# A change to a kernel

A Trainium2 kernel in raw Bass. Each change is traced through the code before it is run; then its result is given, and at the end why.

## The inputs

The reference program's inputs, by name, type and shape:

~~~text
x: float32 [16, 128, 256]
ctx_2048: float32 [16, 128, 256]
pos_BxS2: int32 [16, 128]
itok_BxS_4096_4607: int32 [16, 128]
L0_ffn_w1: float32 [1024, 256]
L0_ffn_w2: float32 [256, 1024]
L1_xattn_Wq: float32 [2048, 256]
L1_xattn_Wk: float32 [512, 256]
L1_xattn_Wv: float32 [512, 256]
L1_xattn_Wo: float32 [256, 2048]
L1_xattn_q_norm_w: float32 [128]
L1_xattn_k_norm_w: float32 [128]
L1_ffn_w1: float32 [704, 256]
L1_ffn_w2: float32 [704, 256]
L1_ffn_w3: float32 [256, 704]
~~~

## The kernel

This version passes the check below. Parts that the changes do not touch are left out, as marked.

~~~python
from contextlib import ExitStack
import concourse.bass as bass
from concourse import mybir
F32 = mybir.dt.float32
F16 = mybir.dt.float16
BF16 = mybir.dt.bfloat16
I32 = mybir.dt.int32
ALU = mybir.AluOpType
ACT = mybir.ActivationFunctionType
AX = mybir.AxisListType
P = 128
BATCHES = 16
D = 256
# ... lines 14 to 21 left out
    def __init__(self, i, per, off, total, before=0, first=0):
        self.i, self.per, self.off, self.total = i, per, off, total
        self.before, self.first = before, first
# ... lines 25 to 41 left out
def wait(eng, sem, value):
    if isinstance(value, Count):
        assert value.least > 0, (sem, value.least)
        eng.wait_ge(sem, value.value)
    elif value > 0:
        eng.wait_ge(sem, value)
def wait_alone(core, eng, *signals):
    assert all(value.least > 0 for _, value in signals if isinstance(value, Count)), signals
    signals = [(sem, eng.to_reg(value.value) if isinstance(value, Count) else value) for sem, value in signals]
    if any(not isinstance(value, int) for _, value in signals):
        eng.wait_ge(core.consts_ready, 1)
    for sem, value in signals:
        if not isinstance(value, int) or value > 0:
            eng.wait_ge(sem, value)
def units(eng, total, per, lag, body, before=0, peeled=None):
# ... lines 57 to 65 left out
class Core:
    def __init__(self, nc, ctx):
        self.nc, self.ctx = nc, ctx
        self.psum = ctx.enter_context(nc.psum_tensor("psum", [P, 8, 512], F32))
# ... lines 70 to 72 left out
        self.part_done = self.sem("part_done")
    def sb(self, name, shape, dt=F32):
        return self.ctx.enter_context(self.nc.sbuf_tensor(name, shape, dt))
    def local(self, name, shape, dt=F32):
        rows, *free = shape
        size = 1
        for n in free:
            size *= n
        words = -(-size * {F32: 4, I32: 4, F16: 2, BF16: 2}[dt] // 4)
        at, self.used = self.used, self.used + words
        assert self.used <= ARENA, (name, self.used)
        got = self.arena[0:rows, at:at + words]
        if dt != F32:
            got = got.bitcast(dt)
        names = " ".join(f"d{k}" for k in range(len(free)))
        if len(free) > 1:
            got = got.rearrange(f"p ({names}) -> p {names}", **{f"d{k}": n for k, n in enumerate(free)})
        return got
    def new_part(self):
        self.used = 0
    def sem(self, name):
        return self.ctx.enter_context(self.nc.semaphore(name))
    def bank(self, n, dt=F32):
        b = self.psum[:, n, :]
        return b if dt == F32 else b.bitcast(dt)
def end_part(core, n):
    def barrier(eng):
        eng.drain().then_inc(core.part_done, 1)
        eng.wait_ge(core.part_done, 5 * (n + 1))
    return barrier
def constants(core):
    c = core
    c.ident = c.sb("ident", [P, P])
    c.ident_h = c.sb("ident_h", [P, P], F16)
    c.ones_h = c.sb("ones_h", [P, P], F16)
    c.minus_off = c.sb("minus_off", [P, P], F16)
    c.same_head = c.sb("same_head", [P, P])
    c.low_half = c.sb("low_half", [P, 1])
    c.high_half = c.sb("high_half", [P, 1])
    c.minus_half = c.sb("minus_half", [P, 16])
    c.ones = c.sb("ones", [P, P])
    c.consts_ready = c.sem("consts_ready")
    step = c.sem("consts_step")
    def pool(eng):
        eng.memset(c.ident[:, :], 0.0).then_inc(step, 1)
        eng.memset(c.same_head[:, :], 1.0).then_inc(step, 1)
        eng.memset(c.minus_half[:, :], -0.5).then_inc(step, 1)
        eng.memset(c.ones[:, :], 1.0).then_inc(step, 1)
        eng.memset(c.ones_h[:, :], 1.0).then_inc(step, 1)
        eng.memset(c.minus_off[:, :], -OFFSET / P).then_inc(step, 1)
        eng.wait_ge(step, 6)
        eng.affine_select(out=c.ident[:, :], in_=c.ident[:, :], compare_op=ALU.not_equal, fill=1.0,
                          base=0, pattern=[[-1, P]], channel_multiplier=1).then_inc(step, 1)
        same = c.same_head[:, :].rearrange("p (h d) -> p h d", d=16)
        eng.affine_select(out=same, in_=same, compare_op=ALU.is_ge, fill=0.0, base=0,
                          pattern=[[-16, 8], [0, 16]], channel_multiplier=1).then_inc(step, 1)
        eng.wait_ge(step, 8)
        eng.affine_select(out=same, in_=same, compare_op=ALU.is_ge, fill=0.0, base=15,
                          pattern=[[16, 8], [0, 16]], channel_multiplier=-1).then_inc(step, 1)
        eng.wait_ge(step, 9)
        eng.tensor_copy(c.ident_h[:, :], c.ident[:, :]).then_inc(step, 1)
        even = c.same_head[:, :].rearrange("p (h d) -> p h d", d=32)
        eng.tensor_tensor(c.low_half[:, :], even[:, 0, 0:1], even[:, 1, 0:1], ALU.add).then_inc(step, 1)
        eng.wait_ge(step, 11)
        eng.tensor_tensor(c.high_half[:, :], even[:, 2, 0:1], even[:, 3, 0:1], ALU.add).then_inc(step, 1)
        eng.wait_ge(step, 12)
        eng.tensor_tensor(c.low_half[:, :], c.low_half[:, :], c.high_half[:, :], ALU.add).then_inc(step, 1)
        eng.wait_ge(step, 13)
        eng.tensor_scalar(c.high_half[:, :], c.low_half[:, :], -1.0, 1.0, ALU.mult, ALU.add)\
           .then_inc(c.consts_ready, 1)
    return pool
def part_a(core, x_in, ctx_in):
    c, nc = core, core.nc
    HEADS, HD = 8, 16
    TINY = 1e-24
# ... lines 148 to 156 stand in the diff
    eps = c.local("eps_a", [P, 1])
    log_var = c.local("log_var_a", [P, 1])
# ... lines 159 to 177 stand in the diff
    LEN_BANK, VT_BANK = c.bank(6), c.bank(7)
    UNITS = (0, 2, 1, 3)
    v_rows = lambda b: v_t[:, b % SLOTS, :, :, 0:HD]
    def values_of(b, k, h):
        m = k * HEADS // 2 + h // 2
        both = v_t[:, b % SLOTS, m, :, :].rearrange("p s d -> p (s d)")
        return both[:, 32 * (h % 2):32 * (h % 2) + 32]
    def batch(s, lag):
        b = s - lag
        return b if 0 <= b < BATCHES else None
    def sync(eng):
        def load(b):
            n = b % SLOTS
            wait(eng, S["unit"], b - SLOTS + 1)
            wait(eng, S["vt"], b - SLOTS + 1)
            eng.dma_start(c.x_rows[:, b, :], x_in[b, :, :]).then_inc(loaded[n], 16)
            eng.dma_start(yc[:, n, 1, :], ctx_in[b, :, :]).then_inc(loaded[n], 16)
        for b in range(AHEAD):
            load(b)
        for s in range(STEPS):
# ... lines 198 to 220 stand in the diff
        eng.memset(v_t[:, :, :, :, :], 0.0).then_inc(S["consts"], 1)
        eng.wait_ge(S["consts"], 2)
        eng.memset(ones_at[:, 0, 0:HD], 1.0).then_inc(S["consts"], 1)
        eng.memset(ones_at[:, 1, HD:2 * HD], 1.0).then_inc(S["consts"], 1)
        for s in range(STEPS):
            b = batch(s, ROWS)
            if b is not None:
                both = yc[:, b % SLOTS, :, :].rearrange("p a n -> p (a n)")
                eng.wait_ge(S["y"], b + 1)
                wait(eng, S["sums"], b - 1)
# ... lines 231 to 246 stand in the diff
            if b is not None:
                eng.wait_ge(S["ratio"], b + 1)
                eng.tensor_tensor(c.x_rows[:, b, :], c.x_rows[:, b, :], ratio[:, b % 2, :], ALU.add)\
# ... lines 250 to 256 stand in the diff
            eng.activation(probs[:, m, :, :, :].rearrange("p a b n -> p (a b n)"),
                           score_banks(m).rearrange("p a n -> p (a n)"), ACT.Exp, scale=5.0).then_inc(S["exps"], 1)
        for s in range(STEPS):
            main, ahead = batch(s, MAIN), batch(s, MAIN - 1)
            if main is not None:
                exponential(main, 2)
            b = batch(s, ROWS)
            if b is not None:
                eng.wait_ge(S["stats"], 2 * (b + 1))
                wait(eng, S["rstd"], 2 * b)
                eng.activation(log_var[:, :], mv[:, b % 2, 1:2], ACT.Ln, bias=eps[:, :]).then_inc(S["rstd"], 1)
                eng.wait_ge(S["rstd"], 2 * b + 1)
                wait(eng, S["y"], b)
                eng.activation(rstd[:, :], log_var[:, :], ACT.Exp, scale=-0.5).then_inc(S["rstd"], 1)
            if main is not None:
                exponential(main, 3)
            b = batch(s, UNIT)
            if b is not None:
                p = b % 2
                eng.wait_ge(S["clipped"], b + 1)
                eng.activation(length[:, p, :], length[:, p, :], ACT.Ln, scale=LIFT).then_inc(S["rlen"], 1)
                eng.wait_ge(S["rlen"], 2 * b + 1)
                eng.activation(LEN_BANK, length[:, p, :], ACT.Exp, scale=-0.5).then_inc(S["rlen"], 1)
            if ahead is not None:
# ... lines 281 to 287 stand in the diff
                b = done
                eng.wait_ge(S["values"], 2 * (b + 1))
                wait(eng, S["ratio"], b - 1)
                eng.reciprocal(inverse[:, b % 2, :], value_bank(b)[:, D:2 * D]).then_inc(S["inverse"], 1)
            if unit is not None:
                b = unit
                eng.wait_ge(S["sums"], b + 1)
                wait(eng, S["rlen"], 2 * (b - 1))
                eng.tensor_scalar(length[:, b % 2, :], LEN_BANK, TINY, None, ALU.max).then_inc(S["clipped"], 1)
            if done is not None:
                b = done
                eng.wait_ge(S["inverse"], b + 1)
                wait(eng, S["out"], b - 1)
                eng.tensor_tensor(ratio[:, b % 2, :], value_bank(b)[:, 0:D], inverse[:, b % 2, :], ALU.mult)\
                   .then_inc(S["ratio"], 1)
            b = batch(s, ROWS)
            if b is not None:
                eng.wait_ge(S["rstd"], 2 * (b + 1))
                wait(eng, S["unit"], b - SLOTS + 1)
                wait(eng, S["sq"], b - SLOTS + 1)
                eng.tensor_scalar(yc[:, b % SLOTS, 0, :], c.x_rows[:, b, :], mv[:, b % 2, 0:1], rstd[:, :],
                                  ALU.subtract, ALU.mult).then_inc(S["y"], 1)
            if unit is not None:
                b = unit
                eng.wait_ge(S["vt"], b + 1)
                wait(eng, S["values"], 2 * (b - SLOTS + 1))
                wait(eng, S["ctx"], 2 * (b - SLOTS + 1))
# ... lines 315 to 324 stand in the diff
                wait(eng, S["stats"], 2 * (b - 1))
                eng.bn_stats(stats[:, b % 2, :], c.x_rows[:, b, :]).then_inc(S["stats"], 1)
                eng.wait_ge(S["stats"], 2 * b + 1)
                wait(eng, S["y"], b - 1)
                wait(eng, S["rstd"], 2 * (b - 1))
# ... lines 330 to 344 stand in the diff
            eng.wait_ge(S["exps"], 4 * b + 2 * half + 2)
            if half == 0:
                eng.wait_ge(S["v"], b + 1)
                wait(eng, S["ratio"], b - 1)
            for k in range(2):
                for kind in range(2):
                    for m in (2 * half, 2 * half + 1):
                        for j in range(2):
                            h = 4 * j + UNITS[m]
                            r = 32 * (h // 2)
                            w = values_of(b, k, h) if kind == 0 else ones_at[:, half, :]
                            mm = eng.matmul(value_bank(b)[r:r + 32, D * kind:D * kind + D], w, probs[:, m, j, k, :],
                                            start=(half == 0 and k == 0 and kind == 0), stop=(half == 1 and k == 1 and kind == 1))
            mm.then_inc(S["values"], 1)
        for s in range(STEPS):
            main, ahead, b = batch(s, MAIN), batch(s, MAIN - 1), batch(s, UNIT)
            if main is not None:
                scores(main, 2)
            if b is not None:
                n = b % SLOTS
                eng.wait_ge(loaded[n], 32 * (b // SLOTS + 1))
                wait(eng, S["v"], b)
                for k in range(2):
                    t = eng.transpose(VT_BANK[:, P * k:P * k + P], yc[:, n, 1, P * k:P * k + P], c.ident[:, :])
                t.then_inc(S["vt"], 1)
                eng.wait_ge(S["sq"], b + 1)
                wait(eng, S["unit"], b)
                eng.matmul(LEN_BANK, c.same_head[:, :], sq[:, b % 2, :], start=True, stop=True)\
                   .then_inc(S["sums"], 1)
            if main is not None:
                scores(main, 3)
                values(main, 0)
            if ahead is not None:
                scores(ahead, 0)
                scores(ahead, 1)
            if main is not None:
                values(main, 1)
    return sync, pool, scalar, vector, tensor
class Ternary:
    def __init__(self, core, name, dram, k):
        self.name, self.dram, self.k = name, dram, k
        self.outs, self.ins = dram.shape
        self.blocks, self.chunks = -(-self.outs // P), -(-self.ins // P)
        self.t = core.sb("t_" + name, [P, self.chunks, self.blocks * P], F16)
        self.colsum = core.sb("cs_" + name, [P, self.outs], F16)
        self.mean = None
def prepare_ternary(core, drams):
    c = core
    M = [Ternary(c, name, dram, k) for k, (name, dram) in enumerate(drams)]
    c.ternary = {m.name: m for m in M}
    colsum = c.local("colsum_w", [P, len(M)])
    c.w_mean = c.sb("w_mean", [P, len(M)])
    per = c.local("per_w", [P, len(M)])
    for m in M:
        m.mean = c.w_mean[:, m.k:m.k + 1]
    raw = [c.local("raw_" + m.name, [P, m.blocks, m.ins]) for m in M]
    q = [c.local("q_" + m.name, [P, m.blocks, m.ins], F16) for m in M]
    loaded = [c.sem(f"w_loaded{m.k}") for m in M]
    S = {n: c.sem("w_" + n) for n in ("padded", "sums", "total", "mean", "per", "scaled", "clipped", "quant",
                                      "turned", "evicted", "summed", "colsum")}
    GROUPS = [(m, k, range(a, min(a + 8, m.blocks))) for m in M for k in range(m.chunks)
              for a in range(0, m.blocks, 8)]
    BANKS = 3
    PIECES = [(m, a, min(a + 512, m.outs)) for m in M for a in range(0, m.outs, 512)]
    FINISHED = {m.name: max(n for n, g in enumerate(GROUPS) if g[0] is m) + 1 for m in M}
# ... lines 410 to 418 left out
    def pool(eng):
        for m, r in zip(M, raw):
            eng.wait_ge(S["per"], m.k + 1)
            arrived(eng, m)
            eng.tensor_scalar(r[:, :, :], r[:, :, :], per[:, m.k:m.k + 1], ROUND, ALU.mult, ALU.add)\
               .then_inc(S["scaled"], 1)
    def vector(eng):
# ... lines 426 to 429 left out
        for m, r in zip(M, raw):
            arrived(eng, m)
            eng.tensor_reduce(colsum[:, m.k:m.k + 1], r[:, :, :], AX.XY, ALU.add, apply_absolute_value=True)\
               .then_inc(S["sums"], 1)
        eng.wait_ge(S["total"], 1)
        for m in M:
            eng.tensor_scalar(m.mean, c.bank(7)[:, m.k:m.k + 1], 1.0 / (m.outs * m.ins), 1e-5, ALU.mult, ALU.max)\
# ... lines 437 to 440 left out
        for m, r in zip(M, raw):
            eng.wait_ge(S["scaled"], m.k + 1)
            eng.tensor_scalar(r[:, :, :], r[:, :, :], ROUND - 1.0, ROUND + 1.0, ALU.max, ALU.min)\
               .then_inc(S["clipped"], 1)
        for n, (m, k, blocks) in enumerate(GROUPS):
            w = min(P, m.ins - k * P)
            eng.wait_ge(S["turned"], n + 1)
            eng.tensor_copy(m.t[0:w, k, blocks[0] * P:(blocks[-1] + 1) * P],
                            c.bank(n % BANKS, F16)[0:w, 0:len(blocks) * P]).then_inc(S["evicted"], 1)
    def scalar(eng):
        for m, r, t in zip(M, raw, q):
            eng.wait_ge(S["clipped"], m.k + 1)
            eng.activation(t[:, :, :], r[:, :, :], ACT.Copy, bias=-ROUND).then_inc(S["quant"], 1)
        for n, (m, a, z) in enumerate(PIECES):
            eng.wait_ge(S["summed"], n + 1)
            eng.activation(m.colsum[:, a:z], c.bank(n % BANKS)[:, 0:z - a], ACT.Copy).then_inc(S["colsum"], 1)
    def tensor(eng):
        eng.wait_ge(c.consts_ready, 1)
        eng.wait_ge(S["sums"], len(M))
        eng.matmul(c.bank(7)[:, 0:len(M)], c.ones[:, :], colsum[:, :], start=True, stop=True)\
           .then_inc(S["total"], 1)
        for n, (m, k, blocks) in enumerate(GROUPS):
# ... lines 463 to 466 left out
            for j, blk in enumerate(blocks):
                t = eng.transpose(c.bank(n % BANKS, F16)[0:w, P * j:P * j + P], q[m.k][:, blk, k * P:k * P + w],
                                  c.ident_h[:, :])
            t.then_inc(S["turned"], 1)
        for n, (m, a, z) in enumerate(PIECES):
# ... lines 472 to 474 left out
            for k in range(m.chunks):
                w = min(P, m.ins - k * P)
                mm = eng.matmul(c.bank(n % BANKS)[:, 0:z - a], c.ones_h[0:w, :], m.t[0:w, k, a:z],
                                start=(k == 0), stop=(k == m.chunks - 1))
            mm.then_inc(S["summed"], 1)
    return sync, pool, scalar, vector, tensor
def ffn_signals(c):
    S = {n: c.sem(f"ffn_{n}") for n in (
        "guards", "stats", "mean", "yc", "mx1", "mx2", "g", "inv", "a", "am", "ram", "mul", "dq", "q1", "q2",
        "wide", "gelu", "act", "ss2", "narrow", "out")}
    c.ffn_reached = {**{n: 0 for n in S}, "turned": 0, **{("turned2", p): 0 for p in range(3)}}
    turned1 = [c.sem(f"ffn_turned1{p}") for p in range(2)]
    turned2 = [c.sem(f"ffn_turned2{p}") for p in range(3)]
    return S, turned1, turned2, c.sem("ffn_kept")
def part_ffn(core, name, up, gate, down, x_dram):
# ... lines 490 to 496 left out
    ROWS, SMALL, INNER, DOWN, LAST = 1, 2, 4, 9, 10
    STEPS = N + LAST
    SLOTS = 6
    yc = c.local("yc_" + name, [P, 2, D])
# ... lines 501 to 503 left out
    q1 = c.local("q1_" + name, [P, 2, D], F16)
    q2 = c.local("q2_" + name, [P, 2, CHUNKS2 * P], F16)
    q1_t = c.local("q1t_" + name, [P, 2, 2, P], F16)
    q2_t = c.local("q2t_" + name, [P, 3, CHUNKS2, P], F16)
    stats = c.local("stats_" + name, [P, 2, 6])
    mv = c.local("mv_" + name, [P, SLOTS, 2])
    minus_mean = c.local("mm_" + name, [P, SLOTS, 1])
    small = {n: c.local(f"{n}_{name}", [P, SLOTS, 2]) for n in ("v", "g", "inv", "mx", "a", "am", "ram", "mul", "dq")}
    dq_gate = c.local("dqg_" + name, [P, SLOTS, 1])
    worth = c.local("worth_" + name, [P, 3])
    guard = c.local("guard_" + name, [P, 2, 2])
    S, turned1, turned2, kept = c.ffn_signals
# ... lines 516 to 519 left out
    c.ffn_reached = {n: base[n] + by for n, by in (
        ("guards", 2 + 3 if gate is None else 3 + 4 + (CHUNKS2 * P > WIDE)), ("turned", 16 * (N // 2)),
        *((("turned2", p), 16 * len(range(p, N, 3))) for p in range(3)),
        ("stats", N), ("mean", 3 * N), ("yc", N), ("mx1", N), ("mx2", N), ("q1", N), ("q2", N), ("wide", N),
# ... lines 524 to 526 left out
    HALF = WIDE // 2
    down_bank = lambda t: c.bank(t % 2)[:, 0:D]
# ... lines 529 to 537 left out
    def pair(s, lag):
# ... lines 539 to 542 left out
        return j % SLOTS, slice(0 if first else 1, 2 if second else 1)
    def pairs_before(s, lag):
        return sum(pair(n, lag) is not None for n in range(s))
    def sync(eng):
        for s in range(STEPS + 1):
# ... lines 548 to 559 left out
            t = tile(s, LAST)
# ... lines 561 to 565 left out
    def pool(eng):
        if gate is None:
            eng.memset(guard[:, 0, 0:1], 1e-24 / D * LN_EPS).then_inc(S["guards"], 1)
# ... lines 569 to 577 left out
        for s in range(STEPS + 1):
            at = pair(s, ROWS)
            if at:
                slot, cols = at
                eng.wait_ge(S["g"], base["g"] + pairs_before(s, ROWS) + 1)
# ... lines 583 to 585 left out
            if t is not None:
# ... lines 587 to 589 left out
                eng.tensor_scalar(q1[:, t % 2, :], yc[:, t % 2, :], small["mul"][:, t % SLOTS, 0:1], OFFSET,
                                  ALU.mult, ALU.add).then_inc(S["q1"], 1)
            t = tile(s, SMALL + K)
            if t is not None:
# ... lines 594 to 596 left out
                eng.tensor_scalar(q2[:, t % 2, 0:WIDE], act2[:, t % 4, :], small["mul"][:, (t + K) % SLOTS, 1:2], OFFSET,
                                  ALU.mult, ALU.add).then_inc(S["q2"], 1)
    def scalar(eng):
        def centre(t):
# ... lines 601 to 604 left out
            eng.activation(yc[:, t % 2, :], c.x_rows[:, t, :], ACT.Identity, bias=minus_mean[:, t % SLOTS, :])\
               .then_inc(S["yc"], 1)
        def square(t):
            eng.wait_ge(S["act"], base["act"] + t + 1)
            eng.wait_ge(S["ss2"], base["ss2"] + t)
            eng.activation(junk[:, :], act2[:, t % 4, :], ACT.Square, scale=WIDE**-0.5,
                           accum_out=small["v"][:, (t + K) % SLOTS, 1:2]).then_inc(S["ss2"], 1)
        for s in range(STEPS + 1):
            if gate is not None:
                if tile(s, INNER + 1) is not None:
                    square(tile(s, INNER + 1))
                if tile(s, ROWS) is not None:
                    centre(tile(s, ROWS))
            t = tile(s, INNER)
            if t is not None:
                eng.wait_ge(S["wide"], base["wide"] + t + 1)
                if gate is None:
                    eng.wait_ge(S["dq"], base["dq"] + t + 1)
                    eng.activation(act1[:, t % 2, :], up_view(t), ACT.Gelu, scale=small["dq"][:, t % SLOTS, 0:1])\
# ... lines 624 to 630 left out
                else:
# ... lines 632 to 634 left out
                    eng.activation(act1[:, t % 2, :], gate_view(t), ACT.Silu, scale=dq_gate[:, t % SLOTS, :])\
                       .then_inc(S["gelu"], 1)
    def vector(eng):
        means = [up.mean, down.mean] + ([gate.mean] if gate is not None else [])
        for n, m in enumerate(means):
            eng.tensor_copy(worth[:, n:n + 1], m).then_inc(S["guards"], 1)
        eng.wait_ge(S["guards"], base["guards"] + len(means) + (3 if gate is None else 4) + (CHUNKS2 * P > WIDE))
        def largest(k, t):
            slot = t % SLOTS if k == 1 else (t + K) % SLOTS
            src = yc[:, t % 2, :] if k == 1 else act2[:, t % 4, :]
            eng.tensor_reduce(small["mx"][:, slot, k - 1:k], src, AX.X, ALU.max, apply_absolute_value=True)\
               .then_inc(S[f"mx{k}"], 1)
        dq_done = 0
        for s in range(STEPS + 1):
            at = pair(s, ROWS)
            if at:
                slot, cols = at
                if tile(s, ROWS) is not None:
                    eng.wait_ge(S["mean"], base["mean"] + 3 * tile(s, ROWS) + 2)
                if tile(s, ROWS + K) is not None:
                    eng.wait_ge(S["ss2"], base["ss2"] + tile(s, ROWS + K) + 1)
# ... lines 656 to 658 left out
                else:
                    eng.tensor_tensor(small["a"][:, slot, cols], small["v"][:, slot, cols], guard[:, 1, cols], ALU.mult)\
                       .then_inc(S["a"], 1)
                    eng.wait_ge(S["a"], base["a"] + pairs_before(s, ROWS) + 1 + pairs_before(s, SMALL))
# ... lines 663 to 666 left out
            if now:
# ... lines 668 to 673 left out
                eng.tensor_tensor(small["a"][:, slot, cols], small["mx"][:, slot, cols], small["inv"][:, slot, cols],
                                  ALU.mult).then_inc(S["a"], 1)
            t = tile(s, LAST)
            if t is not None:
                eng.wait_ge(S["narrow"], base["narrow"] + t + 1)
                eng.wait_ge(S["dq"], base["dq"] + t + K + 1 + (0 if gate is None else min(t + K + 1, N)))
                eng.scalar_tensor_tensor(c.x_rows[:, t, :], down_bank(t), small["dq"][:, (t + K) % SLOTS, 1:2],
                                         c.x_rows[:, t, :], ALU.mult, ALU.add).then_inc(S["out"], 1)
            if now:
                eng.wait_ge(S["a"], base["a"] + number + (pairs_before(s + 1, ROWS) if gate is not None else 0))
                eng.tensor_scalar(small["am"][:, slot, cols], small["a"][:, slot, cols], 1e-5, 1.0 / 127.0,
                                  ALU.max, ALU.mult).then_inc(S["am"], 1)
            t = tile(s, 0)
            if t is not None:
                eng.bn_stats(stats[:, t % 2, :], c.x_rows[:, t, :]).then_inc(S["stats"], 1)
# ... lines 689 to 691 left out
            if t is not None:
                eng.wait_ge(S["stats"], base["stats"] + t + 1)
                eng.bn_aggr(mv[:, t % SLOTS, :], stats[:, t % 2, :]).then_inc(S["mean"], 1)
            if now:
                eng.wait_ge(S["ram"], base["ram"] + number)
                eng.tensor_tensor(small["mul"][:, slot, cols], small["inv"][:, slot, cols], small["ram"][:, slot, cols],
                                  ALU.mult).then_inc(S["mul"], 1)
            if t is not None:
                eng.wait_ge(S["mean"], base["mean"] + 3 * t + 1)
                eng.tensor_copy(small["v"][:, t % SLOTS, 0:1], mv[:, t % SLOTS, 1:2]).then_inc(S["mean"], 1)
                eng.tensor_scalar(minus_mean[:, t % SLOTS, :], mv[:, t % SLOTS, 0:1], -1.0, None, ALU.mult)\
                   .then_inc(S["mean"], 1)
            if now:
                done = 0
                if tile(s, SMALL) is not None and gate is not None:
                    eng.tensor_tensor(dq_gate[:, slot, :], small["am"][:, slot, 0:1], worth[:, 2:3], ALU.mult)\
                       .then_inc(S["dq"], 1)
                eng.tensor_tensor(small["dq"][:, slot, cols], small["am"][:, slot, cols], worth[:, cols], ALU.mult)\
                   .then_inc(S["dq"], 1)
            t = tile(s, ROWS)
            if t is not None:
                if gate is None:
                    if t >= 2:
                        eng.wait_ge(S["q1"], base["q1"] + t - 1)
                    eng.tensor_scalar(yc[:, t % 2, :], c.x_rows[:, t, :], minus_mean[:, t % SLOTS, :], None, ALU.add)\
                       .then_inc(S["yc"], 1)
# ... lines 718 to 721 left out
            if t is not None:
                eng.wait_ge(S["yc"], base["yc"] + t + 1)
                largest(1, t)
            t3 = tile(s, INNER)
            if gate is not None and t3 is not None:
# ... lines 727 to 731 left out
                eng.scalar_tensor_tensor(act2[:, t3 % 4, :], up_view(t3), small["dq"][:, t3 % SLOTS, 0:1],
                                         act1[:, t3 % 2, :], ALU.mult, ALU.mult).then_inc(S["act"], 1)
# ... lines 734 to 736 left out
    def tensor(eng):
        for s in range(STEPS + 1):
            t = tile(s, INNER)
            if t is not None:
# ... lines 741 to 744 left out
                for w in (up, gate):
# ... lines 746 to 748 left out
                    while a < WIDE:
# ... lines 750 to 754 left out
                        for k in range(2):
                            mm = eng.matmul(to, q1_t[:, t % 2, k, :], w.t[:, k, a:z], start=False, stop=(k == 1))
                        at += z - a
                        a = z
                mm.then_inc(S["wide"], 1)
            t = tile(s, DOWN)
            if t is not None:
# ... lines 762 to 765 left out
                for k in range(CHUNKS2):
                    w = min(P, down.ins - k * P)
                    mm = eng.matmul(down_bank(t), q2_t[0:w, t % 3, k, :], down.t[0:w, k, 0:D], start=False,
                                    stop=(k == CHUNKS2 - 1))
                mm.then_inc(S["narrow"], 1)
    return sync, pool, scalar, vector, tensor
HEADS, KV_HEADS, HEAD_DIM = 16, 4, 128
SHARE = HEADS // KV_HEADS
HALF = HEAD_DIM // 2
W_SCALE = 64.0
def prepare_attention(core, wq, wk, wv, wo, q_norm, k_norm, pos_ctx, pos_x, inv_freq):
    c = core
    c.wq_t = c.sb("wq_t", [P, 2, 2, HEADS * HEAD_DIM], F16)
    c.wkv_t = c.sb("wkv_t", [P, 2, 2, KV_HEADS, 2, HEAD_DIM], F16)
    c.wo_t = c.sb("wo_t", [P, 2, HEADS, D], F16)
# ... lines 781 to 784 left out
    wkv_raw = c.local("raw_wkv", [P, 2048]).rearrange("p (b n) -> p b n", n=D)
    wo_raw = c.ctx_t[:, :, :, :].rearrange("p b s n -> p (b s n)").bitcast(F32).rearrange("p (b n) -> p b n", b=2)
    rows = c.local("rows_w", [1, 2 * HEAD_DIM + HALF])
# ... lines 788 to 794 left out
    loaded = {n: c.sem("p_loaded_" + n) for n in ("wq", "wk", "wo", "rows", "pos")}
    S = {n: c.sem("p_" + n) for n in ("turned", "high", "low", "rows", "posf", "post", "postc", "freq", "trig",
                                      "norms", "angle", "abs")}
    BANKS = 4
    GROUPS = []
    for k in range(2):
        for a in range(0, HEADS, 4):
# ... lines 802 to 806 left out
    for r in range(2):
        for a in range(0, HEADS, 4):
# ... lines 809 to 813 left out
    def sync_tables(eng):
        eng.dma_start(pos_i[0:BATCHES, :], pos_ctx).then_inc(loaded["pos"], 16)
        eng.dma_start(pos_i[BATCHES:2 * BATCHES, :], pos_x).then_inc(loaded["pos"], 16)
        for n, w in enumerate((q_norm, k_norm)):
            eng.dma_start(rows[:, HEAD_DIM * n:HEAD_DIM * n + HEAD_DIM], w.rearrange("(a n) -> a n", a=1))\
               .then_inc(loaded["rows"], 16)
        eng.dma_start(rows[:, 2 * HEAD_DIM:], inv_freq).then_inc(loaded["rows"], 16)
    def sync_weights(eng):
        eng.dma_start(wq_raw, wq.rearrange("(b p) n -> p b n", p=P)).then_inc(loaded["wq"], 16)
        for n, w in enumerate((wk, wv)):
# ... lines 824 to 828 left out
    def scalar_tables(eng):
# ... lines 830 to 833 left out
        for kind in range(2):
            part = slice(BATCHES * kind, BATCHES * kind + BATCHES)
            eng.activation(c.trig[:, :, 2 * kind + 1, :], angle[:, part, :], ACT.Sin)
            eng.activation(c.trig[:, :, 2 * kind, :], turns[:, part, :], ACT.Sin, scale=-1.0, bias=half_pi[:, :])
    def scalar_weights(eng):
        for n, (w, _, to) in enumerate(GROUPS):
            eng.wait_ge(S["turned"], n + 1)
            eng.activation(to[0], shaped(n), ACT.Copy, scale=W_SCALE).then_inc(S["high"], 1)
    def vector_tables(eng):
# ... lines 843 to 846 left out
        eng.wait_ge(S["rows"], 1)
        wide = c.bank(5)[:, 0:2 * HEAD_DIM + HALF]
        eng.tensor_copy(freq[:, :], wide[:, 2 * HEAD_DIM:]).then_inc(S["freq"], 1)
        eng.tensor_scalar(c.norm_cos[:, 0, :], wide[:, 0:HEAD_DIM], HEAD_DIM**-0.5, None, ALU.mult)\
# ... lines 851 to 854 left out
        eng.tensor_scalar(c.norm_sin[:, :, HALF:], c.norm_cos[:, :, HALF:], -1.0, None, ALU.mult)\
# ... lines 856 to 859 left out
        eng.tensor_tensor(angle, pos_t[:, :].unsqueeze(2).broadcast_to([P, J, HALF]),
                          freq[:, :].unsqueeze(1).broadcast_to([P, J, HALF]), ALU.mult).then_inc(S["angle"], 1)
        eng.wait_ge(S["angle"], 1)
        eng.tensor_scalar(turns, angle, 0.15915494309189535, ROUND, ALU.mult, ALU.add).then_inc(S["angle"], 1)
        eng.wait_ge(S["angle"], 2)
        eng.tensor_scalar(turns, turns, ROUND, None, ALU.subtract).then_inc(S["angle"], 1)
        high, middle = 6.28125, 0.00193023681640625
        low = 6.283185307179586 - high - middle
        for n, part in enumerate((high, middle, low)):
            eng.wait_ge(S["angle"], 3 + n)
            eng.scalar_tensor_tensor(angle, turns, -part, angle, ALU.mult, ALU.add).then_inc(S["angle"], 1)
        eng.wait_ge(S["angle"], 6)
        eng.tensor_scalar(angle, angle, 3.1415925, -3.1415925, ALU.min, ALU.max).then_inc(S["angle"], 2)
    def vector_weights(eng):
        for n, (w, _, to) in enumerate(GROUPS):
            eng.wait_ge(S["high"], n + 1)
            eng.scalar_tensor_tensor(to[1], shaped(n), W_SCALE, to[0], ALU.mult, ALU.subtract).then_inc(S["low"], 1)
    def tensor_tables(eng):
# ... lines 878 to 881 left out
        eng.wait_ge(loaded["rows"], 48)
        eng.matmul(c.bank(5)[:, 0:2 * HEAD_DIM + HALF], c.ones[0:1, :], rows[:, :], start=True, stop=True)\
           .then_inc(S["rows"], 1)
    def tensor_weights(eng):
# ... lines 886 to 888 left out
        for n, (w, blocks, _) in enumerate(GROUPS):
            eng.wait_ge(loaded[w], NEEDS[w])
            if n >= BANKS:
                eng.wait_ge(S["low"], n - BANKS + 1)
            for j, blk in enumerate(blocks):
# ... lines 894 to 897 left out
def prepare(core, ternary, attention):
    core.x_rows = core.sb("x_rows", [P, BATCHES, D])
    core.ctx_t = core.sb("ctx_t", [P, BATCHES, 2, 2 * P], F16)
# ... lines 901 to 909 left out
def part_c(core):
    c = core
    GROUPS = KV_HEADS
    TOTAL = BATCHES * GROUPS
    KEYS = 2 * P
    QK = 2 * SHARE * P + 2 * KEYS
    ROWS, HALVES, PROJ, QK_TURN, SCORE, PROBS, LOWS, ATTEND, OUT = 1, 2, 4, 5, 6, 7, 8, 9, 10
    LAST = OUT + GROUPS
# ... lines 918 to 920 left out
    y_t = c.local("yt_c", [P, 2, 2, 2, P], F16)
    qk_t = c.local("qkt_c", [P, 2, QK // P, P], F16)
    p_t = c.local("pt_c", [P, 2, 2, SHARE, 2, P], F16)
    stats = c.local("stats_c", [P, 6])
    mv = c.local("mv_c", [P, 2])
    log_var = c.local("log_var_c", [P, 1])
    rstd = c.local("rstd_c", [P, 1])
    y = c.local("y_c", [P, D])
    y_hl = c.local("yhl_c", [P, 2, D], F16)
    turn = {"q": c.local("qturn_c", [P, 2, 2, HEAD_DIM]), "k": c.local("kturn_c", [P, 2, 2, 2, HEAD_DIM])}
    junk = c.local("junk_c", [P, 6, HEAD_DIM])
    sums = c.local("sums_c", [P, 2, 6])
# ... lines 933 to 939 left out
    qk_hl = c.local("qkhl_c", [P, 2, QK], F16)
    v = c.local("v_c", [P, 8, 2, 2, HEAD_DIM], F16)
# ... lines 942 to 946 left out
    p_hl = c.local("phl_c", [P, 2, 2, SHARE, KEYS], F16)
    a_t = c.local("at_c", [P, 2, 2, SHARE * P], F16)
    Q_BANK, KV_BANK = c.bank(0), c.bank(1)
    kv_view = KV_BANK.rearrange("p (r s d) -> p r s d", r=2, s=2)
    s_banks = lambda u: c.psum[:, 2 + 2 * (u % 2):4 + 2 * (u % 2), :].rearrange("p b (h k) -> p (b h) k", k=KEYS)
    A_BANK, O_BANK = c.bank(6), c.bank(7)[:, 0:D]
# ... lines 953 to 958 left out
    S = {n: c.sem("c_" + n) for n in (
        "eps", "stats", "rstd", "y", "y_hi", "y_lo", "tables", "q", "kv", "ss_k", "ss_q", "r", "q_cs", "q_rot", "k_cs",
        "k_rot", "v_hi", "v_lo", "q_hi", "q_lo", "k_hi", "k_lo", "scores", "top", "bias", "exps", "share", "p_hi",
        "p_lo", "attn", "a_hi", "a_lo", "o", "out")}
    y_turned = [c.sem(f"c_y_turned{p}") for p in range(2)]
    qk_turned = [c.sem(f"c_qk_turned{p}") for p in range(2)]
    p_turned = [c.sem(f"c_p_turned{p}") for p in range(2)]
    def unit(s, lag):
        u = s - lag
        return u if 0 <= u < TOTAL else None
    def batch(s, lag):
        u = s - lag
        return u // GROUPS if 0 <= u < TOTAL and u % GROUPS == 0 else None
    def sync(eng):
        def probs_turn(u, half):
            eng.dma_start_transpose(p_t[:, u % 2, half, :, :, :].rearrange("p h k r -> p (h k) r"),
                                    p_hl[:, u % 2, half, :, :].rearrange("p h k -> p (h k)"))\
               .then_inc(p_turned[u % 2], 16)
        for s in range(STEPS):
            u = unit(s, LOWS)
# ... lines 979 to 981 left out
            u = unit(s, QK_TURN)
            if u is not None:
                eng.wait_ge(S["q_lo"], u + 1)
                eng.wait_ge(S["k_lo"], u + 1)
                wait(eng, S["scores"], u - 1)
                eng.dma_start_transpose(qk_t[:, u % 2, :, :], qk_hl[:, u % 2, :]).then_inc(qk_turned[u % 2], 16)
            b = batch(s, HALVES)
# ... lines 989 to 993 left out
            u = unit(s, PROBS)
# ... lines 995 to 998 left out
    def pool(eng):
# ... lines 1000 to 1004 left out
        for s in range(STEPS):
            u = unit(s, PROJ)
# ... lines 1007 to 1014 left out
            if s < TOTAL and s % GROUPS:
# ... lines 1016 to 1020 left out
                last = eng.tensor_tensor(
                    to.rearrange("p t (s f) -> p t s f", s=2),
                    c.trig[:, b, 2 * row:2 * row + 2, :].unsqueeze(2).broadcast_to([P, 2, 2, HALF]),
                    c.norm[:, n, :, :].rearrange("p t (s f) -> p t s f", s=2), ALU.mult)
                if s % GROUPS == GROUPS - 1:
                    last.then_inc(S["tables"], 1)
            b = batch(s, HALVES)
            if b is not None:
# ... lines 1029 to 1033 left out
                eng.tensor_tensor(y_hl[:, 1, :], y[:, :], y_hl[:, 0, :], ALU.subtract).then_inc(S["y_lo"], 1)
            if u is not None:
                eng.wait_ge(S["q_hi"], u + 1)
                wait(eng, S["bias"], u - (SCORE - PROJ) + 1)
                eng.tensor_tensor(q_hl(u, 1), flat(q_rot[:, :, :]), q_hl(u, 0), ALU.subtract).then_inc(S["q_lo"], 1)
# ... lines 1039 to 1045 left out
                eng.tensor_tensor(k_hl(u, 1), flat(k_rot[:, :, :]), k_hl(u, 0), ALU.subtract).then_inc(S["k_lo"], 1)
    def scalar(eng):
# ... lines 1048 to 1054 left out
        for s in range(STEPS):
            u = unit(s, OUT)
# ... lines 1057 to 1060 left out
            u = unit(s, PROBS)
# ... lines 1062 to 1070 left out
            u = unit(s, PROJ)
            if u is not None:
# ... lines 1073 to 1075 left out
                for h in range(SHARE):
                    last = eng.activation(junk[:, h, :], Q_BANK[:, P * h:P * h + P], ACT.Square,
                                          accum_out=sums[:, u % 2, h:h + 1])
# ... lines 1079 to 1081 left out
                for n in range(2):
                    last = eng.activation(junk[:, SHARE + n, :], kv_view[:, n, 0, :], ACT.Square,
                                          accum_out=sums[:, u % 2, SHARE + n:SHARE + n + 1])
# ... lines 1085 to 1090 left out
                eng.activation(log_ms[:, :], sums[:, u % 2, :], ACT.Ln, scale=1.0 / HEAD_DIM, bias=eps[:, 1:2])\
                   .then_inc(S["r"], 1)
            b = batch(s, ROWS)
            if b is not None:
                eng.wait_ge(S["stats"], 2 * (b + 1))
                wait(eng, S["rstd"], 2 * b)
                eng.activation(log_var[:, :], mv[:, 1:2], ACT.Ln, bias=eps[:, 0:1]).then_inc(S["rstd"], 1)
                eng.wait_ge(S["rstd"], 2 * b + 1)
                wait(eng, S["y"], b)
                eng.activation(rstd[:, :], log_var[:, :], ACT.Exp, scale=-0.5).then_inc(S["rstd"], 1)
            score = unit(s, SCORE)
# ... lines 1102 to 1105 left out
            u = unit(s, PROJ)
# ... lines 1107 to 1114 left out
    def vector(eng):
        def lows(u, half):
            eng.wait_ge(S["p_hi"], 2 * u + half + 1)
            for h in range(2 * half, 2 * half + 2):
                last = eng.scalar_tensor_tensor(p_hl[:, u % 2, 1, h, :], s_banks(u)[:, h, :],
                                                share[:, u % 2, h:h + 1], p_hl[:, u % 2, 0, h, :],
                                                ALU.mult, ALU.subtract)
            last.then_inc(S["p_lo"], 1)
        for s in range(STEPS + 1):
            probs, proj, score, attend = unit(s, PROBS), unit(s, PROJ), unit(s, SCORE), unit(s, OUT)
            if probs is not None:
                u = probs
                eng.wait_ge(S["exps"], u + 1)
                eng.tensor_scalar(part[:, u % 2, :], total[:, u % 2, :], 1.0 / P_SCALE, None, ALU.mult)\
# ... lines 1129 to 1131 left out
            if proj is not None:
# ... lines 1133 to 1136 left out
                eng.tensor_tensor(
                    q_cs[:, :, :, :],
                    Q_BANK.rearrange("p (h d) -> p h d", h=SHARE).unsqueeze(1).broadcast_to([P, 2, SHARE, HEAD_DIM]),
                    turn["q"][:, b % 2, :, :].unsqueeze(2).broadcast_to([P, 2, SHARE, HEAD_DIM]), ALU.mult)\
                   .then_inc(S["q_cs"], 1)
            if attend is not None:
                u = attend
                eng.wait_ge(S["a_hi"], u + 1)
                eng.scalar_tensor_tensor(a_t[:, u % 2, 1, :], A_BANK, A_SCALE, a_t[:, u % 2, 0, :], ALU.mult,
                                         ALU.subtract).then_inc(S["a_lo"], 1)
            if probs is not None:
                lows(probs, 0)
            b = batch(s, LAST)
            if b is not None:
                eng.wait_ge(S["o"], GROUPS * (b + 1))
                eng.scalar_tensor_tensor(c.x_rows[:, b, :], O_BANK, 1.0 / (W_SCALE * W_SCALE * P_SCALE * A_SCALE),
                                         c.x_rows[:, b, :], ALU.mult, ALU.add).then_inc(S["out"], 1)
            if score is not None:
                u = score
                eng.wait_ge(S["scores"], u + 1)
# ... lines 1157 to 1161 left out
                eng.scalar_tensor_tensor(bias[:, u % 2, :], top[:, u % 2, :], -1.0, r_q(u), ALU.mult, ALU.mult)\
# ... lines 1163 to 1165 left out
            if proj is not None:
# ... lines 1167 to 1170 left out
                for n in range(2):
                    last = eng.scalar_tensor_tensor(
                        k_cs[:, :, n, :], kv_view[:, n, 0, :].unsqueeze(1).broadcast_to([P, 2, HEAD_DIM]), r_k(u, n),
                        turn["k"][:, b % 2, :, n, :], ALU.mult, ALU.mult)
                last.then_inc(S["k_cs"], 1)
                eng.tensor_tensor(v[:, u % 8, 1, :, :], kv_view[:, :, 1, :], v[:, u % 8, 0, :, :], ALU.subtract)\
                   .then_inc(S["v_lo"], 1)
            b = batch(s, 0)
            if b is not None:
                wait(eng, S["stats"], 2 * b)
                eng.bn_stats(stats[:, :], c.x_rows[:, b, :]).then_inc(S["stats"], 1)
                eng.wait_ge(S["stats"], 2 * b + 1)
                wait(eng, S["y"], b)
                wait(eng, S["rstd"], 2 * b)
                eng.bn_aggr(mv[:, :], stats[:, :]).then_inc(S["stats"], 1)
            b = batch(s, ROWS)
            if b is not None:
                eng.wait_ge(S["rstd"], 2 * (b + 1))
                wait(eng, S["y_lo"], b)
                eng.tensor_scalar(y[:, :], c.x_rows[:, b, :], mv[:, 0:1], rstd[:, :], ALU.subtract, ALU.mult)\
                   .then_inc(S["y"], 1)
    PASSES = ((0, 0), (0, 1), (1, 0))
    def tensor(eng):
        for s in range(STEPS):
            u = unit(s, PROJ)
            if u is not None:
# ... lines 1197 to 1201 left out
                for k in range(2):
                    for x, w in PASSES:
                        mm = eng.matmul(Q_BANK, y_t[:, b % 2, x, k, :],
# ... lines 1205 to 1207 left out
                mm.then_inc(S["q"], 1)
                wait(eng, S["v_lo"], u)
                for row in range(2):
                    n = 0
                    for k in range(2):
                        for x, w in PASSES:
                            x_t = y_t[:, b % 2, x, k, :] if row else c.ctx_t[:, b, x, P * k:P * k + P]
                            mm = eng.matmul(KV_BANK[:, KEYS * row:KEYS * row + KEYS], x_t,
# ... lines 1216 to 1218 left out
                mm.then_inc(S["kv"], 1)
            u = unit(s, SCORE)
            if u is not None:
                eng.wait_ge(qk_turned[u % 2], 16 * (u // 2 + 1))
                wait(eng, S["p_lo"], 2 * (u - 1))
                for h in range(SHARE):
                    for n, (q, k) in enumerate(PASSES):
                        mm = eng.matmul(s_banks(u)[:, h, :], q_head(u, q, h), k_keys(u, k), start=(n == 0), stop=(n == 2))
                mm.then_inc(S["scores"], 1)
            u = unit(s, ATTEND)
            if u is not None:
# ... lines 1230 to 1233 left out
                for k in range(2):
                    for x, w in PASSES:
                        mm = eng.matmul(A_BANK, v[:, u % 8, x, k, :], p_t[:, u % 2, w, :, k, :],
                                        start=(n == 0), stop=(n == 5))
                        n += 1
                mm.then_inc(S["attn"], 1)
            u = unit(s, OUT)
            if u is not None:
# ... lines 1242 to 1245 left out
                for h in range(SHARE):
                    for n, (a, w) in enumerate(PASSES):
                        mm = eng.matmul(O_BANK, a_t[:, u % 2, a, P * h:P * h + P], c.wo_t[:, w, SHARE * g + h, :],
                                        start=(g == 0 and h == 0 and n == 0),
                                        stop=(g == GROUPS - 1 and h == SHARE - 1 and n == 2))
                mm.then_inc(S["o"], 1)
    return sync, pool, scalar, vector, tensor
def program(nc, x, ctx_in, pos_ctx, pos_x, b_w1, b_w2, wq, wk, wv, wo, q_norm, k_norm, d_w1, d_w2, d_w3,
            inv_freq, out):
    with ExitStack() as ctx:
        core = Core(nc, ctx)
# ... lines 1257 to 1266 left out
        for n, make in enumerate(makers):
            core.new_part()
            parts.append((make(), end_part(core, n)))
        block = ctx.enter_context(nc.Block())
# ... lines 1271 to 1300 left out
def kernel(**inputs):
# ... lines 1302 to 1308 left out
    args = [nc.dram_tensor("in_" + name, a.shape, mybir.dt.from_np(a.dtype), kind="ExternalInput").ap()
            for name, a in arrays.items()]
    out = nc.dram_tensor("out_x", (BATCHES, P, D), F32, kind="ExternalOutput").ap()
# ... lines 1312 to 1314 left out
~~~

## The check

Each version is built for the chip and then run in the instruction-level simulator with its race detector on. The run must end, and the outputs must be finite and agree with the reference within bounds. A version can fail by a data race, a semaphore race, a deadlock, NaN or inf, wrong values, a read of memory that it has not written, or a refusal by the build. The simulator fills memory that was never written with NaN and refuses most reads of bytes that still belong to an earlier tile.

## Change 1, to the kernel above

~~~diff
--- before.py
+++ after.py
@@ -148,9 +148,8 @@
     LIFT = 2.0**20
     SLOTS = 4
     AHEAD = 2
-    ROWS, UNIT, MAIN, LAST = 1, 2, 5, 6
+    ROWS, UNIT, MAIN, LAST = 1, 2, 4, 5
     STEPS = BATCHES + LAST + 1
-    split_dram = nc.dram_tensor("split_scratch", [2, HEADS, 4, HD, 2 * D], F16, kind="Internal").ap()
     yc = c.local("yc_a", [P, SLOTS, 2, D])
     stats = c.local("stats_a", [P, 2, 6])
     mv = c.local("mv_a", [P, 2, 2])
@@ -159,19 +158,17 @@
     rstd = c.local("rstd_a", [P, 1])
     sq = c.local("sq_a", [P, 2, 2 * D])
     length = c.local("length_a", [P, 2, 2 * D])
-    unit_rows = c.local("unit_a", [P, 2, 2 * D])
-    halves = c.local("halves_a", [P, 2, 2, 2 * D], F16)
-    stack = c.local("stack_a", [P, 2, 2, 4, D], F16)
+    q_unit = c.local("q_unit_a", [P, 2, D])
+    k_unit = c.local("k_unit_a", [P, 2, 2, D])
+    of_parity = c.local("of_parity_a", [P, 2])
     v_t = c.local("v_t", [P, SLOTS, 8, 2, 48])
     ones_at = c.local("ones_at_a", [P, 2, 2 * HD])
     probs = c.local("probs_a", [P, 4, 2, 2, D])
     inverse = c.local("inverse_a", [P, 2, D])
     ratio = c.local("ratio_a", [P, 2, D])
     loaded = [c.sem(f"a_loaded{n}") for n in range(SLOTS)]
-    stored = [c.sem(f"a_stored{n}") for n in range(2)]
-    stacked = [c.sem(f"a_stacked{n}") for n in range(2)]
     S = {n: c.sem("a_" + n) for n in (
-        "consts", "stats", "rstd", "y", "sq", "vt", "v", "ctx", "sums", "clipped", "rlen", "unit", "high", "low",
+        "consts", "stats", "rstd", "y", "sq", "vt", "v", "ctx", "sums", "clipped", "rlen", "unit",
         "scores", "exps", "values", "inverse", "ratio", "out")}
     score_banks = lambda m: c.psum[:, 2 * (m % 2):2 * (m % 2) + 2, :]
     value_bank = lambda b: c.bank(4 + b % 2)
@@ -198,23 +195,6 @@
             b = batch(s, -AHEAD)
             if b is not None:
                 load(b)
-            b = batch(s, UNIT)
-            if b is not None:
-                p = b % 2
-                eng.wait_ge(S["high"], b + 1)
-                wait(eng, stacked[p], 64 * (b // 2))
-                eng.dma_start(split_dram[p, :, 0, :, 0:D], halves[:, p, 0, 0:D]).then_inc(stored[p], 16)
-                eng.dma_start(split_dram[p, :, 2, :, :], halves[:, p, 0, :]).then_inc(stored[p], 16)
-                eng.dma_start(split_dram[p, :, 3, :, D:2 * D], halves[:, p, 0, D:2 * D]).then_inc(stored[p], 16)
-                eng.wait_ge(S["low"], b + 1)
-                eng.dma_start(split_dram[p, :, 1, :, :], halves[:, p, 1, :]).then_inc(stored[p], 16)
-                eng.wait_ge(stored[p], 64 * (b // 2 + 1))
-                wait(eng, S["scores"], 4 * (b - 1))
-                for j in range(2):
-                    for n in range(2):
-                        src = split_dram[p, 4 * j:4 * j + 4, n:n + 3, :, D * n:D * n + D]
-                        eng.dma_start(stack[64 * j:64 * j + 3 * HD, p, n, :, :],
-                                      src.rearrange("h s d n -> (s d) h n")).then_inc(stacked[p], 16)
     def pool(eng):
         eng.memset(eps[:, :], LN_EPS).then_inc(S["consts"], 1)
         eng.memset(ones_at[:, :, :], 0.0).then_inc(S["consts"], 1)
@@ -231,16 +211,9 @@
                 eng.tensor_tensor(sq[:, b % 2, :], both, both, ALU.mult).then_inc(S["sq"], 1)
             b = batch(s, UNIT)
             if b is not None:
-                p = b % 2
                 to = lambda x: c.ctx_t[:, b, x, :].rearrange("p (m s d) -> p m s d", s=2, d=HD)
                 eng.wait_ge(S["v"], b + 1)
                 eng.tensor_copy(to(0), v_rows(b)).then_inc(S["ctx"], 1)
-                eng.wait_ge(S["unit"], b + 1)
-                wait(eng, stored[p], 64 * (b // 2))
-                eng.tensor_copy(halves[:, p, 0, :], unit_rows[:, p, :]).then_inc(S["high"], 1)
-                eng.wait_ge(S["high"], b + 1)
-                eng.tensor_tensor(halves[:, p, 1, :], unit_rows[:, p, :], halves[:, p, 0, :], ALU.subtract)\
-                   .then_inc(S["low"], 1)
                 eng.wait_ge(S["ctx"], 2 * b + 1)
                 eng.tensor_tensor(to(1), v_rows(b), to(0), ALU.subtract).then_inc(S["ctx"], 1)
             b = batch(s, LAST)
@@ -250,7 +223,7 @@
                    .then_inc(S["out"], 1)
     def scalar(eng):
         eng.preload_act_table_set("natural_log_exp_and_others")
-        eng.wait_ge(S["consts"], 1)
+        eng.wait_ge(S["consts"], 7)
         def exponential(b, m):
             eng.wait_ge(S["scores"], 4 * b + m + 1)
             wait(eng, S["values"], 2 * (b - 1) + m // 2 + 1)
@@ -281,7 +254,9 @@
                 exponential(ahead, 0)
                 exponential(ahead, 1)
     def vector(eng):
-        eng.wait_ge(S["consts"], 3)
+        for e, half in enumerate((c.low_half, c.high_half)):
+            eng.tensor_scalar(of_parity[:, e:e + 1], half[:, :], LIFT**0.5, None, ALU.mult).then_inc(S["consts"], 1)
+        eng.wait_ge(S["consts"], 7)
         for s in range(STEPS):
             done, unit = batch(s, LAST), batch(s, UNIT)
             if done is not None:
@@ -315,10 +290,12 @@
                 eng.tensor_copy(v_rows(b), VT_BANK[:, 0:D].rearrange("p (m s d) -> p m s d", s=2, d=HD))\
                    .then_inc(S["v"], 1)
                 eng.wait_ge(S["rlen"], 2 * (b + 1))
-                wait(eng, S["low"], b - 1)
-                eng.scalar_tensor_tensor(unit_rows[:, b % 2, :], LEN_BANK, LIFT**0.5,
-                                         yc[:, b % SLOTS, :, :].rearrange("p a n -> p (a n)"), ALU.mult, ALU.mult)\
-                   .then_inc(S["unit"], 1)
+                wait(eng, S["scores"], 4 * (b - 1))
+                for e in range(2):
+                    eng.scalar_tensor_tensor(k_unit[:, b % 2, e, :], LEN_BANK[:, D:2 * D], of_parity[:, e:e + 1],
+                                             yc[:, b % SLOTS, 1, :], ALU.mult, ALU.mult)
+                eng.scalar_tensor_tensor(q_unit[:, b % 2, :], LEN_BANK[:, 0:D], LIFT**0.5, yc[:, b % SLOTS, 0, :],
+                                         ALU.mult, ALU.mult).then_inc(S["unit"], 1)
             b = batch(s, 0)
             if b is not None:
                 eng.wait_ge(loaded[b % SLOTS], 32 * (b // SLOTS + 1))
@@ -330,15 +307,17 @@
                 eng.bn_aggr(mv[:, b % 2, :], stats[:, b % 2, :]).then_inc(S["stats"], 1)
     def tensor(eng):
         eng.wait_ge(c.consts_ready, 1)
-        eng.wait_ge(S["consts"], 5)
+        eng.wait_ge(S["consts"], 7)
         def scores(b, m):
             if m == 0:
-                eng.wait_ge(stacked[b % 2], 64 * (b // 2 + 1))
+                eng.wait_ge(S["unit"], b + 1)
             wait(eng, S["exps"], 4 * b + m - 1)
             for k in range(2):
                 for j in range(2):
-                    rows = stack[64 * j:64 * j + 3 * HD, b % 2, :, UNITS[m], :]
-                    mm = eng.matmul(score_banks(m)[:, j, D * k:D * k + D], rows[:, 1, P * k:P * k + P], rows[:, 0, :],
+                    h = 4 * j + UNITS[m]
+                    r = 32 * (h // 2)
+                    mm = eng.matmul(score_banks(m)[:, j, D * k:D * k + D],
+                                    k_unit[r:r + 32, b % 2, h % 2, P * k:P * k + P], q_unit[r:r + 32, b % 2, :],
                                     start=True, stop=True)
             mm.then_inc(S["scores"], 1)
         def values(b, half):
~~~

### Trace

1. Hunks in order.
 - Constants: `MAIN, LAST` become 4, 5; `split_dram` goes.
 - Locals: `unit_rows`, `halves`, `stack` go; `q_unit`, `k_unit`, `of_parity` come. Semaphores `stored`, `stacked`, `high`, `low` go.
 - `sync`: the DRAM split and restacking go.
 - `pool`: the `halves` work goes.
 - `scalar`: the opening wait on `consts` goes from 1 to 7.
 - `vector`: two `tensor_scalar` into `of_parity`, each incrementing `consts`; its wait goes from 3 to 7.
 - `vector`, UNIT: three products into `k_unit`, `q_unit`, guarded by `scores`.
 - `tensor`: `consts` wait from 5 to 7; scores read `k_unit`, `q_unit` 32 rows at a time.

2. Space. Removed per partition: `unit_rows` 4 KiB, `halves` 4 KiB, `stack` 8 KiB. Added: `q_unit` 2 KiB, `k_unit` 4 KiB, `of_parity` 8 bytes. The arena use shrinks.

3. Removed semaphores. Are any waits left on `high`, `low`, `stored` or `stacked`? In the printed part_a code every use is in a removed line, and the vector's `wait(eng, S["low"], b - 1)` became a wait on `scores`. Nothing dangles.

4. Who writes `low_half` and `high_half` before the vector's first read? `constants` writes them on the pool and ends with `.then_inc(c.consts_ready, 1)`; the vector's new lines wait on nothing in part_a. However, `prepare` allocates `core.x_rows` and `core.ctx_t`, which part_a uses, so `prepare` is made earlier. `end_part` has each engine drain, increment `part_done` and wait for `5 * (n + 1)`. If the pool's constants run in or before that earlier part, the barrier orders the read. The emission lines (1271 to 1300) are left out, so this stays likely, not shown.

5. Parity values. `even[:, i, 0:1]` is column 32i of `same_head`, which is 1 for rows with p // 16 == 2i. The four sum to 1 on even 16-row groups; `high_half` is one minus that. Head h occupies rows 16h to 16h+15, inside r = 32 * (h // 2), and `k_unit[..., h % 2, ...]` zeroes the other head of the pair. A 32-row contraction therefore gives head h alone. The `LIFT**0.5` factor sits once in q and once in `of_parity`, as it sat on both halves of `unit_rows`. Values agree.

6. Operands of the scores matmul: both fp32, both starting at partition r in {0, 32, 64, 96}, 32 rows; output 128 rows by 256 columns in one bank. For m = 0: j=0 gives h=0, r=0, first bank; j=1 gives h=4, r=64, second bank. The Trainium skill's PSUM page says that different row tiles must not write one bank at the same time. Within one m each bank sees one r only (k=0 and k=1 repeat it). The same bank next sees another r at m+2, behind `wait(eng, S["exps"], 4 * b + m - 1)`: for b=0, m=2 that is exps ≥ 1, meaning m=0 was read out. Closed.

7. Buffer reuse. Products for b overwrite slot b % 2, last used by b-2. `wait(eng, S["scores"], 4 * (b - 1))` at b=2 asks 4, all scores of batch 0. At b=15 it asks 56, scores through batch 13. The two unsignalled `k_unit` writes precede the signalling `q_unit` write on the same strict-FIFO engine, and `scores(b, 0)` waits `unit` ≥ b+1. `LEN_BANK` and `yc` reuse wait on `unit`, after all three reads. Closed.

8. Deadlock with the shorter lags? Step s=6: main=2, ahead=3, UNIT b=4, done=1. Vector unit(4) waits scores ≥ 12, which is `scores(2, 3)`. Tensor reaches that in the same step after `scores(2, 2)`, the transpose and the length matmul, which need `v` 4, `sq` 5 and `unit` 4, all earlier or from the pool. `scores(2, 3)` needs exps ≥ 10, that is m=0 and 1 of batch 2, run as ahead at s=5. Scalar's `exponential(2, 3)` precedes its length work, and `scores(2, 3)` does not need vector's unit(4). Vector's `done` values(1) came at tensor step 5. At s=20, main is None and only done=15 is left. No cycle.

9. Count of `consts`. Pool increments: `eps`, `ones_at` zero, `v_t` zero, then two ones writes: 5. Vector adds 2. Total 7, and scalar, vector and tensor all wait for 7, so those three waits are exact.

10. A fourth wait on `consts` is in the pool and was not changed: `eng.wait_ge(S["consts"], 2)`, between the zero memsets and `eng.memset(ones_at[:, 0, 0:HD], 1.0)`. Before the change only pool instructions incremented this semaphore, so 2 meant `eps` and `ones_at` done. Can it now be met otherwise? The vector's two increments come first in its stream, with no wait in front of them and nothing that makes them follow the pool's memsets. Both may land while the pool has completed none: the count is 2 and the pool passes with the zero memset of `ones_at` not known complete. Or `eps` plus one vector increment makes 2. So one wait can be met by different sets of increments, unordered with each other.

11. Consequence on data: the later write of ones overlaps the zero memset of `ones_at` on the same engine, and the GPSIMD page says that consecutive pool instructions do not order themselves across cores. Here each core owns the same partitions in both, so wrong values are unlikely. The fault is the ambiguous wait, with an unproved write-after-write on `ones_at` behind it. This does not depend on batch or step: it is in the prologue.

12. Weighing: arithmetic, PSUM use, reuse guards and lags hold. The printed fault is the pool's threshold of 2 on `consts`, now shared between two engines with no order between their increments. It is met at the very start of part_a and is visible on every schedule to a detector that asks which increments can satisfy a wait. Second is a data race on `ones_at` by the same cause; third, the unseen order of `low_half`. The forecast is a semaphore race.

Verdict before the run: it fails with a semaphore race (chance of passing: 10 in 100).

### Result

The version failed with a semaphore race.

~~~text
SemaphoreRace: Pool (I-1013) waits for semaphore $141 a_consts >= 2, which can be met by DVE (I-6007) (incremented it to 1), Pool (I-1009) (incremented it to 2) and also by DVE (I-6007) (incremented it to 1), DVE (I-6008) (incremented it to 5): on hardware the wait may pass after either.
~~~

## Trying a fix

Step 10 found this: the Pool wait I-1013 for a_consts >= 2, counted with Pool I-1009, can also count DVE I-6007 and I-6008, the two of_parity products. Both increments must be ordered after that wait; a vector wait for the Pool's five increments supplies this.

~~~diff
--- before.py
+++ after.py
@@ -255,4 +255,5 @@
                 exponential(ahead, 1)
     def vector(eng):
+        eng.wait_ge(S["consts"], 5)
         for e, half in enumerate((c.low_half, c.high_half)):
             eng.tensor_scalar(of_parity[:, e:e + 1], half[:, :], LIFT**0.5, None, ALU.mult).then_inc(S["consts"], 1)
~~~

Only the Pool's five increments can reach 5, and the last two follow its wait for 2, so both vector increments come after that wait. The Pool prologue waits for nothing from the vector, so no cycle arises, and the total stays 7. No space is added. The remaining risk is a second fault behind this one, such as the unseen ordering of low_half, likely covered by the part barrier. Chance of passing: 88 in 100.

The patched version passed the check.

The run confirms that the patched version passes; it was not run on a chip. The patch cures the fault, with no other place shown to mend. "Both increments must be ordered after that wait" is too strict: after the increments that the wait counts would do, as would a semaphore of their own. The patch gives up the overlap of the two `of_parity` products with the Pool's opening memsets.

## Why change 1 failed

By the checker's message, a wait that different sets of increments can meet is a race. Before the change only Pool incremented `consts` in part_a, so 2 meant its first two memsets.

Chip harm is unclear. The early wait guards only the two writes of `ones_at`, both from partition 0, so each core writes its own rows, and step 11's hazard is between different cores. Wrong data is unlikely.

The trace in hindsight. Step 10 decided it.

Step 6 has a false statement, "The same bank next sees another r at m+2". With `UNITS = (0, 2, 1, 3)`, m=0 uses h=0 and 4, and m=2 uses h=1 and 5; r is 0 and 64 both times. For m=1 and m=3 it is 32 and 96, so each bank keeps one r.

Step 4 rested on left-out lines. The printed message names the Pool's wait on `a_consts`, not the vector's read of `low_half` and `high_half`, so that read is not what failed; whether the part barrier orders the read rests on the left-out lines. The second fault of step 12, the unordered writes of `ones_at`, is gone there, because the vector adds to `consts` only after all five Pool increments.

To carry over. When an engine starts to increment an existing semaphore, recheck every wait on it, the unchanged intermediate ones included, for a second set of increments that could meet its threshold.
